# Ternary gated MLP followed by conditioned multi-head attention and GELU MLP

A Trainium2 kernel in raw Bass, and a series of changes to it. Each change is traced through the code, then its result is given.

The kernel handles 32 blocks of 128 tokens in groups of four, first through a gated MLP with ternary down weights, then through 16-head attention and a second MLP. Queries and keys are split into bf16 parts and stacked by DMA, so that one matmul per head forms the scores with the maximum already subtracted. In each attention step the tensor engine writes scores into the three bank pairs of `PAIRS` and weighted values into `AV_BANK`; the scalar engine exponentiates into `probs`, the vector engine takes maxima and normalizes, and Pool splits the maxima. Each engine runs its own program, and counting semaphores such as `b_s2`, `b_exp`, `b_av` and `b_turn` order every buffer shared between them.

## The inputs

The reference program's inputs, by name, type and shape:

~~~text
x: float32 [32, 128, 128]
cond_256: float32 [32, 32]
fside_BxS_0: float32 [32, 128]
L0_cond_norm_w: float32 [128, 32]
L0_cond_up_w: float32 [1024, 128]
L0_cond_down_w: float32 [128, 512]
L1_cond_W_t1: float32 [128, 32]
L1_cond_b_t1: float32 [128]
L1_cond_W_t2: float32 [128, 128]
L1_cond_b_t2: float32 [128]
L1_cond_W_c: float32 [768, 128]
L1_cond_b_c: float32 [768]
L1_cond_W_qkv: float32 [384, 128]
L1_cond_b_qkv: float32 [384]
L1_cond_W_o: float32 [128, 128]
L1_cond_b_o: float32 [128]
L1_cond_W_f1: float32 [512, 128]
L1_cond_b_f1: float32 [512]
L1_cond_W_f2: float32 [128, 512]
L1_cond_b_f2: float32 [128]
~~~

## The kernel

This version passes the check below. Parts that the changes do not touch are left out, as marked.

~~~python
from contextlib import ExitStack
import numpy as np
import concourse.bass as bass
from concourse import mybir
F32 = mybir.dt.float32
BF16 = mybir.dt.bfloat16
I16 = mybir.dt.int16
ALU = mybir.AluOpType
ACT = mybir.ActivationFunctionType
X_AXIS = mybir.AxisListType.X
P = 128
B = 32
D = 128
C = 32
FF = 512
FC = FF // P
NH = 16
DH = D // NH
GRP = 4
GT = GRP * P
NG = B // GRP
Q_PART = [0, 0, 0, 1, 1, 2]
K_PART = [0, 1, 2, 0, 1, 0]
HROWS = 64
SLOTS = NH // 2
STACKS = 3
LEAD = 3
VW = 32
VPITCH = 160
WINDOW = [0, 32, 80, 112]
ONES_AT = [16, 49]
PAIRS = [(1, 2), (3, 4), (5, 6)]
AV_BANK, MISC_BANK, X_BANK = 0, 7, 0
BF16_ONES = float(np.array([0x3f803f80], dtype=np.uint32).view(np.float32)[0])
ROUND = 1.5 * 2.0 ** 23
SHIFT = 2.0 ** 14
ROUND_UP = ROUND + SHIFT
LN_LAG = 7
A_STEPS = B + LN_LAG
B_AT = B + LEAD
CONST_DONE = 32
FIRST = dict(eye=P, t2=D, scale_fside=B, b_t1=1, b_t2=1)
EARLY = dict(up=2 * FF, down=FF)
LATE = dict(cw=6 * D, b_c=6, wq=D, wk=D, wv=D, wo=D, f1=FF, f2=FF, b_q=1, b_k=1, b_v=1, b_o=1,
            b_f1=FC, b_f2=1)
def columns(widths):
    at, out = 0, {}
    for name, w in widths.items():
        out[name] = (at, at + w)
        at += w
    return out, at
FIRST_AT, FIRST_W = columns(FIRST)
EARLY_AT, EARLY_W = columns(EARLY)
LATE_AT, LATE_W = columns(LATE)
EARLY_PROJ = {13: ("q", 0), 15: ("k", 0), 17: ("v", 0), 21: ("q", 1), 23: ("k", 1)}
def late_proj(b):
    name, ahead = {3: ("q", 9), 0: ("k", 8), 2: ("v", 2)}.get(b % GRP, (None, 0))
    g = (b + ahead) // GRP
    first = {"q": 2, "k": 2, "v": 1}.get(name, NG)
    return (name, g) if name and first <= g < NG else None
FRONT = {27: ("proj", 0), 28: ("res", 0), 29: ("proj", 1), 30: ("norm", 0)}
FRONT_END = {30: ("res", 1)}
def numbered():
    shared, pairs, owner = [], [], []
    def attention(b):
        on, pre = 0 <= b < B, 0 <= b + LEAD < B
        if on:
            pairs.append(("exp", b, 0))
        if pre:
            pairs.append(("max", b + LEAD, 0))
        if on:
            pairs.append(("exp", b, 1))
        if late_proj(b):
            shared.append(late_proj(b))
        if b in FRONT:
            shared.append(FRONT[b])
        if 0 <= b + LEAD - 1 < B:
            shared.append(("m", b + LEAD - 1))
        if pre:
            pairs.append(("max", b + LEAD, 1))
        if b in FRONT_END:
            shared.append(FRONT_END[b])
# ... lines 83 to 94 left out
SHARED_FILLS, FILLS, OWNER = numbered()
SHARED = {f: n for n, f in enumerate(f for f in SHARED_FILLS if f[0] not in ("proj", "res", "norm"))}
FILL_AT = {f: n for n, f in enumerate(FILLS)}
def before_fill(kind, b, r):
    n = FILL_AT[kind, b, r]
    earlier = [m for m in range(n) if OWNER[m] == OWNER[n]]
    return FILLS[earlier[-1]] if earlier else None
def build(nc, x, first, early, late, cond, out):
    x_d = x.rearrange("b t d -> t b d")
    out_d = out.rearrange("b t d -> t b d")
    with ExitStack() as ctx:
        def sb(name, shape, dt=F32):
            return ctx.enter_context(nc.sbuf_tensor(name, shape, dt))
        def sem(name):
            return ctx.enter_context(nc.semaphore(name))
        def sems(name, n):
            return [sem(f"{name}{k}") for k in range(n)]
# ... lines 112 to 116 left out
        def we(name):
            a, b = EARLY_AT[name]
            return w_early[:, a:b]
        def wf(name):
            a, b = FIRST_AT[name]
            return w_first[:, a:b]
        def wl(name):
            a, b = LATE_AT[name]
            return w_late[:, a:b]
# ... lines 126 to 161 left out
        mv = sb("mv", [P, GRP, 2])
        var_e = sb("var_e", [P, GRP])
        rstd = sb("rstd", [P, GRP])
        xn_tile = sb("xn_tile", [P, GRP, D])
        feat = sb("feat", [D, B * P])
        q_f, k_f = sb("q_f", [D, GT]), sb("k_f", [D, GT])
        q_rest, k_rest = sb("q_rest", [D, GT]), sb("k_rest", [D, GT])
        q_part, k_part = sb("q_part", [D, 3, GT], BF16), sb("k_part", [D, 3, GT], BF16)
        q_st = [sb(f"q_st{n}", [P, SLOTS, GT], BF16) for n in range(STACKS)]
        k_st = [sb(f"k_st{n}", [P, SLOTS, GT], BF16) for n in range(STACKS)]
        v_pad = sb("v_pad", [P, 2, GRP, NH // 4, VPITCH])
        mx = sb("mx", [P, 2, 2, 2, 4])
        m_rest = sb("m_rest", [P, NH])
        m_part = sb("m_part", [P, 2, 2, 4, SLOTS], BF16)
        m_T = sb("m_T", [HROWS, 2, P], BF16)
        probs = sb("probs", [P, 4, 2, 4, P])
        o_turn = sb("o_turn", [P, NH // 2, 32])
        rinv = sb("rinv", [P, NH // 2, 2])
        o_norm = sb("o_norm", [P, NH // 2, 2, DH])
        projT = sb("projT", [D, GRP, P])
        xc = sb("xc", [P, GRP, D])
        xn = sb("xn", [P, GRP, D])
        h2T = sb("h2T", [D, GT])
        g_act = sb("g_act", [P, FC, GT])
        yT = sb("yT", [D, GRP, P])
        out_t = sb("out_t", [P, GRP, D])
        psum = ctx.enter_context(nc.psum_tensor("psum", [P, 8, 512], F32))
        def bank(n):
            return psum[:, n, :]
        x_loaded = sems("x_loaded", NG)
        first_loaded, up_gate_loaded, up_val_loaded, down_loaded, late_loaded, cond_loaded = (
# ... lines 193 to 214 left out
        block = ctx.enter_context(nc.Block())
        def mm(o, w, m, start=True, stop=True, shares=False):
            return nc.tensor.matmul(o, w, m, start=start, stop=stop, skip_group_check=shares)
        def tile_cols(t, b, n=1):
            return t[:, b * D:(b + n) * D]
        def q_done(g):
            return 16 * 7 * (g // STACKS + 1) + (CONST_DONE if g % STACKS else 0)
        def k_done(g):
            return 16 * 6 * (g // STACKS + 1) + (CONST_DONE if g % STACKS else 0)
        @block.sync
        def _(sp):
            sp.dma_start(w_cond[:, :], cond).then_inc(cond_loaded, 16)
            for g in range(NG):
                if g == 2:
                    sp.dma_start(w_late[:, :], late).then_inc(late_loaded, 16)
                sp.dma_start(x_tok[:, g * GT:(g + 1) * GT], x_d[:, g * GRP:(g + 1) * GRP, :]).then_inc(x_loaded[g], 16)
            def stack_q(g, rows):
                for r in rows:
                    sp.dma_start(q_st[g % STACKS][r:P:DH, :, :], q_part[:, Q_PART[r], :]).then_inc(q_stacked[g % STACKS], 16)
            def stack_k(g, rows):
                for r in rows:
                    sp.dma_start(k_st[g % STACKS][r:P:DH, :, :], k_part[:, K_PART[r], :]).then_inc(k_stacked[g % STACKS], 16)
            def clear_max(g):
                sp.dma_start(q_st[g % STACKS][6:P:2 * DH, :, :], zero_b[:, :]).then_inc(q_stacked[g % STACKS], 16)
            def first_q(g):
                sp.wait_ge(q_cast, g + 1)
                if g >= STACKS:
                    sp.wait_ge(b_s2, 2 * GRP * (g - STACKS + 1))
                clear_max(g)
                stack_q(g, [0, 1, 2])
            def second_q_first_k(g):
                sp.wait_ge(q_step, 3 * g + 2)
                stack_q(g, [3, 4])
                sp.wait_ge(k_cast, g + 1)
                stack_k(g, [0, 3, 5])
            def third_q_second_k(g):
                sp.wait_ge(q_step, 3 * g + 3)
                stack_q(g, [5])
                sp.wait_ge(k_step, 3 * g + 2)
                stack_k(g, [1, 4])
            def third_k(g):
                sp.wait_ge(k_step, 3 * g + 3)
                stack_k(g, [2])
# ... lines 258 to 288 left out
            for g in range(NG):
                sp.wait_ge(c_out, g + 1)
                sp.dma_start(out_d[:, g * GRP:(g + 1) * GRP, :], out_t[:, :, :]).then_inc(stored, 16)
            sp.wait_ge(stored, 16 * NG)
        @block.tensor
        def _(pe):
            def scores(kind, c, r, w_st, m_st):
                pair = PAIRS[OWNER[FILL_AT[kind, c, r]]]
                t0 = c % GRP * P
                for j in range(4):
                    for f in range(2):
                        rows = slice(f * HROWS, (f + 1) * HROWS)
                        last = mm(bank(pair[f])[:, j * P:(j + 1) * P], w_st[c // GRP % STACKS][rows, 4 * r + j, t0:t0 + P],
                                  m_st[c // GRP % STACKS][rows, 4 * r + j, t0:t0 + P])
                return last
            def pair_free(kind, c, r):
                was = before_fill(kind, c, r)
                if was is None:
                    pe.wait_ge(a_gate, B)
                    pe.wait_ge(a_hid, B)
                else:
                    pe.wait_ge(b_max if was[0] == "max" else b_exp, 2 * was[1] + was[2] + 1)
            def exp_scores(b, r):
                if r == 0:
                    pe.wait_ge(m_stacked[b % 2], 16 * (b // 2 + 1))
                if (b, r) == (0, 0):
                    pe.wait_ge(a_hintT, B)
                    pe.wait_ge(a_x1, B)
                pair_free("exp", b, r)
                scores("exp", b, r, k_st, q_st).then_inc(b_s2, 1)
            def max_scores(c, r):
                if r == 0 and c % GRP == 0:
                    g = c // GRP
                    pe.wait_ge(q_stacked[g % STACKS], q_done(g))
                    pe.wait_ge(k_stacked[g % STACKS], k_done(g))
                pair_free("max", c, r)
                scores("max", c, r, q_st, k_st).then_inc(b_s, 1)
            def weigh(b, r):
                g, s = b // GRP, b % GRP
                pe.wait_ge(b_exp, 2 * b + r + 1)
                if r == 0:
                    pe.wait_ge(b_turn, b) if b else pe.wait_ge(a_h0T, B)
                    if s == 0:
                        pe.wait_ge(shared_set, SHARED["v", g] + 1)
                for f in range(2):
                    i = f + 2 * r
                    for j in range(4):
                        rows = slice(VW * j, VW * (j + 1))
                        last = mm(bank(AV_BANK)[rows, r * P:(r + 1) * P], v_pad[:, g % 2, s, j, WINDOW[i]:WINDOW[i] + VW],
                                  probs[:, (2 * b + r) % 4, f, j, :], i == 0, f == 1, True)
                last.then_inc(b_av, 1)
            def taken_out(fill):
                kind, n = fill
                if kind in ("proj", "res", "norm"):
                    pe.wait_ge({"proj": c_proj, "res": c_x2, "norm": c_h2T}[kind], n + 1)
                else:
                    pe.wait_ge(shared_set, SHARED[fill] + 1)
            def shared_free(kind, n):
                k = SHARED_FILLS.index((kind, n))
                taken_out(SHARED_FILLS[k - 1]) if k else pe.wait_ge(bias_set, 2)
            def transpose_max(c):
                pe.wait_ge(b_m, 4 * c + 4)
                shared_free("m", c)
                nc.tensor.transpose(bank(MISC_BANK).bitcast(BF16)[0:HROWS, 0:P],
                                    m_part[:, c % 2, :, :, :].rearrange("p f u h -> p (f u h)"), eye_b[:, :]).then_inc(shared_mm, 1)
            def project(name, g):
                pe.wait_ge(shared_set, SHARED["ln", GRP * g + GRP - 1] + 1)
                shared_free(name, g)
                if name == "v":
                    for s in range(GRP):
                        last = mm(bank(MISC_BANK)[:, s * D:(s + 1) * D], tile_cols(feat, GRP * g + s), wl("wv"))
                else:
                    if g == 0:
                        pe.wait_ge(perm_set, 3)
                    last = mm(bank(MISC_BANK), (wq_h if name == "q" else wk_h)[:, :], tile_cols(feat, GRP * g, GRP))
                last.then_inc(shared_mm, 1)
            def output_projection(g, n):
                pe.wait_ge(b_norm, GRP * (g + 1))
                if g:
                    pe.wait_ge(c_proj, g)
                mm(bank(n), wl("wo"), tile_cols(feat, GRP * g, GRP)).then_inc(c_proj_mm, 1)
            def residual(g, n):
                pe.wait_ge(c_proj, g + 1)
                if g:
                    pe.wait_ge(c_x2, g)
                for s in range(GRP):
                    last = nc.tensor.transpose(bank(n)[:, s * P:(s + 1) * P], projT[:, s, :], eye)
                last.then_inc(c_res_mm, 1)
            def normalized_features(g, n):
                pe.wait_ge(c_xn, g + 1)
                if g:
                    pe.wait_ge(c_h2T, g)
                for s in range(GRP):
                    last = nc.tensor.transpose(bank(n)[:, s * P:(s + 1) * P], xn[:, s, :], eye)
                last.then_inc(c_xT, 1)
            def front(kind, g):
                shared_free(kind, g)
                if kind == "proj":
                    output_projection(g, MISC_BANK)
                elif kind == "res":
                    residual(g, MISC_BANK)
                else:
                    normalized_features(g, MISC_BANK)
            def attention(b):
                on, pre = 0 <= b < B, 0 <= b + LEAD < B
                if on:
                    exp_scores(b, 0)
                if pre:
                    max_scores(b + LEAD, 0)
                if on:
                    exp_scores(b, 1)
                if 0 <= b - 1 < B:
                    weigh(b - 1, 0)
                    weigh(b - 1, 1)
                if late_proj(b):
                    project(*late_proj(b))
                if b in FRONT:
                    front(*FRONT[b])
                if 0 <= b + LEAD - 1 < B:
                    transpose_max(b + LEAD - 1)
                if pre:
                    max_scores(b + LEAD, 1)
                if b in FRONT_END:
                    front(*FRONT_END[b])
            def transpose_x(b):
                if b % GRP == 0:
                    pe.wait_ge(x_loaded[b // GRP], 16)
                if b:
                    pe.wait_ge(a_h0T, b)
                nc.tensor.transpose(bank(X_BANK)[:, 0:P], tile_cols(x_tok, b), eye).then_inc(a_xT, 1)
            pe.wait_ge(cond_loaded, 16)
            mm(bank(6)[:, 0:B], w_cond[:, B:B + D], w_cond[:, 0:B])
            mm(bank(6)[:, B:2 * B], w_cond[:, B + D:B + 2 * D], w_cond[:, 0:B]).then_inc(cond_mm, 1)
            pe.wait_ge(first_loaded, 16)
# ... lines 423 to 425 left out
            def gated_mlp(s):
                if s + 1 < B:
                    transpose_x(s + 1)
                if s < B:
                    n = s % 2
                    pe.wait_ge(a_h0T, s + 1)
                    if s == 0:
                        pe.wait_ge(up_gate_loaded, 16)
# ... lines 434 to 436 left out
                if 0 <= s - 2 < B:
                    c, n = s - 2, s % 2
                    pe.wait_ge(a_hrnd, c + 1)
                    pe.wait_ge(a_hintT, c) if c else pe.wait_ge(wternT_set, 1)
                    low = hrnd[:, n, :].bitcast(BF16).rearrange("p (f two) -> p f two", two=2)
                    for f in range(FC):
# ... lines 443 to 500 left out
                def up(f):
                    g = i - 2
                    if 0 <= g < NG:
                        if f == 0:
                            pe.wait_ge(c_h2T, g + 1)
                        if f >= 2:
                            pe.wait_ge(c_gelu[f - 2], g + 1)
                        elif g:
                            pe.wait_ge(c_gelu[f + 2], g)
                        mm(bank(2 + f % 2), wl("f1")[:, f * P:(f + 1) * P], h2T[:, :]).then_inc(c_f1_mm[f], 1)
# ... lines 511 to 539 left out
        def _(act):
# ... lines 541 to 550 left out
            def scale_x(b):
                act.wait_ge(a_xT, b + 1)
                if b == 0:
                    act.wait_ge(scale0_set, 1)
                if b >= 2:
                    act.wait_ge(a_val_mm, b - 1)
                nc.scalar.activation(h0T[:, b % 2, :], bank(X_BANK)[:, 0:P], ACT.Copy, scale=scale0[:, b:b + 1]).then_inc(a_h0T, 1)
            act.wait_ge(t2_set, 1)
            nc.scalar.activation(c_act[:, :], t2[:, :], ACT.Silu).then_inc(c_set, 1)
            nc.scalar.activation(warm[:, :], zero_c[:, :], ACT.Gelu)
            scale_x(0)
            def save_features(c):
                act.wait_ge(shared_mm, SHARED["ln", c] + 1)
                nc.scalar.activation(tile_cols(feat, c), bank(MISC_BANK)[:, 0:P], ACT.Identity,
                                     bias=mods[:, 1, c:c + 1], scale=mods[:, 0, c:c + 1]).then_inc(shared_set, 1)
            def save_projection(name, g):
                act.wait_ge(shared_mm, SHARED[name, g] + 1)
                if name == "v":
                    if g >= 2:
                        act.wait_ge(b_av, 2 * GRP * (g - 1))
                    if g == 0:
                        act.wait_ge(v_const_set, 2)
                    nc.scalar.copy(v_pad[:, g % 2, :, :, :].rearrange("p s j (i c) -> p (s j) i c", c=VPITCH // 4)[:, :, :, 0:DH],
                                   bank(MISC_BANK).rearrange("p (sj i d) -> p sj i d", i=4, d=DH)).then_inc(shared_set, 1)
                elif name == "q":
                    if g:
# ... lines 577 to 582 left out
            def gated_mlp(s):
                if s + 1 < B:
                    scale_x(s + 1)
                if s < B:
                    n = s % 2
                    act.wait_ge(a_gate_mm, s + 1)
                    if s % GRP == 0:
                        act.wait_ge(rstd0_set, s // GRP + 1)
                    if s >= 2:
                        act.wait_ge(a_hid, s - 1)
                    nc.scalar.activation(gate[:, n, :], bank(1 + n), ACT.Gelu, scale=rstd0[:, s:s + 1]).then_inc(a_gate, 1)
                if 0 <= s - 1 < B:
                    c, n = s - 1, (s - 1) % 2
                    act.wait_ge(a_qscale, c + 1)
                    if c >= 2:
                        act.wait_ge(a_hintT_mm, c - 1)
                    nc.scalar.activation(hrnd[:, n, :], hid[:, n, :], ACT.Copy, bias=ROUND_UP,
                                         scale=qscale[:, c % 4:c % 4 + 1]).then_inc(a_hrnd, 1)
                if 0 <= s - LN_LAG < B:
                    if s == LN_LAG:
                        act.wait_ge(mods_set, 6)
                    save_features(s - LN_LAG)
                if s in EARLY_PROJ:
                    if s == 13:
                        act.wait_ge(bias_set, 2)
                    save_projection(*EARLY_PROJ[s])
            def exps(b, r):
                n = 2 * b + r
                pair = PAIRS[OWNER[FILL_AT["exp", b, r]]]
                act.wait_ge(b_s2, n + 1)
                if n >= 4:
                    act.wait_ge(b_av, n - 3)
                nc.scalar.activation(probs[:, n % 4, :, :, :].rearrange("p f j q -> p (f j q)"),
                                     psum[:, pair[0]:pair[1] + 1, :].rearrange("p a b -> p (a b)"), ACT.Exp,
                                     scale=DH ** -0.5).then_inc(b_exp, 1)
            def attention(b):
                on, c = 0 <= b < B, b + LEAD - 1
                if on:
                    exps(b, 0)
                if on:
                    exps(b, 1)
                if late_proj(b):
                    save_projection(*late_proj(b))
                if 0 <= c < B:
                    act.wait_ge(shared_mm, SHARED["m", c] + 1)
                    if c >= 2:
                        act.wait_ge(m_stacked[c % 2], 16 * (c // 2))
                    nc.scalar.copy(m_T[:, c % 2, :], bank(MISC_BANK).bitcast(BF16)[0:HROWS, 0:P]).then_inc(shared_set, 1)
# ... lines 631 to 647 left out
        def _(dve):
            v = nc.vector
            v.memset(half[:, :], -0.5).then_inc(const_set, 1)
            v.memset(zero_c[:, :], 0.0).then_inc(const_set, 1)
            v.memset(eps_c[:, :], 1e-5).then_inc(const_set, 1)
            v.memset(ones[:, :], 1.0).then_inc(const_set, 1)
            v.memset(zero_b[:, :], 0.0).then_inc(const_set, 1)
# ... lines 655 to 660 left out
            dve.wait_ge(t2_mm, 1)
            v.scalar_tensor_tensor(t2[:, :], bank(MISC_BANK)[:, 0:B], wf("b_t2"), wf("scale_fside"), ALU.add, ALU.add).then_inc(t2_set, 1)
            dve.wait_ge(x_loaded[0], 16)
            for b in range(GRP):
                v.tensor_tensor_reduce(sq[:, b * D:(b + 1) * D], tile_cols(x_tok, b), tile_cols(x_tok, b), 1.0, 0.0,
                                       ALU.mult, ALU.add, ssq[:, b:b + 1]).then_inc(ssq_set, 1)
            dve.wait_ge(ssq_set, GRP)
            def mean_squares(g):
                v.tensor_scalar(ms[:, g * GRP:(g + 1) * GRP], ssq[:, g * GRP:(g + 1) * GRP], 1.0 / D, 1e-6,
                                ALU.mult, ALU.add).then_inc(ms_set, 1)
            mean_squares(0)
            v.tensor_copy(eye_b[:, :], eye).then_inc(eye_b_set, 1)
            dve.wait_ge(down_loaded, 16)
            v.tensor_reduce(w_abs[:, :], we("down"), X_AXIS, ALU.add, apply_absolute_value=True).then_inc(wabs_set, 1)
            def quantize_down():
                dve.wait_ge(wabs_mm, 1)
                v.tensor_scalar(w_step[:, :], bank(MISC_BANK)[:, B:B + 1], 1.0 / (D * FF), 1e-5, ALU.mult, ALU.max).then_inc(wstep_set, 1)
                dve.wait_ge(wstep_set, 1)
                v.reciprocal(w_inv[:, :], w_step[:, :]).then_inc(winv_set, 1)
                dve.wait_ge(winv_set, 1)
                v.tensor_scalar(w_rnd[:, :], we("down"), w_inv[:, :], ROUND, ALU.mult, ALU.add).then_inc(wrnd_set, 1)
                dve.wait_ge(wrnd_set, 1)
                v.tensor_scalar(w_int[:, :], w_rnd[:, :], -ROUND, 1.0, ALU.add, ALU.min).then_inc(wint_set, 1)
                dve.wait_ge(wint_set, 1)
                v.tensor_scalar(w_tern[:, :], w_int[:, :], -1.0, None, ALU.max).then_inc(wtern_set, 1)
            def cast_q(g):
                dve.wait_ge(shared_set, SHARED["q", g] + 1)
                if g:
                    dve.wait_ge(q_stacked[(g - 1) % STACKS], q_done(g - 1))
                    dve.wait_ge(q_step, 3 * g)
                v.tensor_copy(q_part[:, 0, :], q_f[:, :]).then_inc(q_cast, 1)
            def cast_k(g):
                dve.wait_ge(shared_set, SHARED["k", g] + 1)
                if g:
                    dve.wait_ge(k_stacked[(g - 1) % STACKS], k_done(g - 1))
                    dve.wait_ge(k_step, 3 * g)
                v.tensor_copy(k_part[:, 0, :], k_f[:, :]).then_inc(k_cast, 1)
            def gated_mlp(s):
# ... lines 699 to 712 left out
                if s < B:
# ... lines 714 to 719 left out
                    dve.wait_ge(a_hid, s + 1)
                    v.tensor_reduce(amax[:, m:m + 1], hid[:, n, :], X_AXIS, ALU.max, apply_absolute_value=True).then_inc(a_amax, 1)
                if s == 0:
                    quantize_down()
                if 0 <= s - 3 < B:
# ... lines 725 to 727 left out
                    dve.wait_ge(a_ystep, c + 1)
                    v.scalar_tensor_tensor(xs, bank(6)[:, 0:D], ystep[:, c % 8:c % 8 + 1], xs, ALU.mult, ALU.add).then_inc(a_x1, 1)
                if s < B:
                    m = s % 4
                    dve.wait_ge(a_amax, s + 1)
                    v.tensor_scalar(qstep[:, m:m + 1], amax[:, m:m + 1], 1e-5, 1.0 / 127.0, ALU.max, ALU.mult).then_inc(a_qstep, 1)
                if 0 <= s - 4 < B:
                    c = s - 4
                    dve.wait_ge(a_stats, c + 1)
                    if c >= 4 and c % 2 == 0:
                        dve.wait_ge(a_xn, c - 2)
                    v.bn_aggr(mv[:, c % 4, :], stats[:, c % 2, :]).then_inc(a_mv, 1)
                if s < B:
                    m = s % 4
# ... lines 742 to 745 left out
                if s % GRP == 1 and s // GRP + 1 < NG:
                    g = s // GRP + 1
                    dve.wait_ge(sq_set, g)
                    v.tensor_reduce(ssq[:, g * GRP:(g + 1) * GRP], sq[:, :].rearrange("p (s d) -> p s d", s=GRP), X_AXIS, ALU.add).then_inc(ssq_set, 1)
                    dve.wait_ge(ssq_set, GRP + g)
                    mean_squares(g)
                if s == 3:
                    dve.wait_ge(mods_mm, 1)
                    dve.wait_ge(late_loaded, 16)
                    for n in range(6):
                        v.tensor_scalar(mods[:, n, :], bank(MISC_BANK)[:, n * B:(n + 1) * B], wl("b_c")[:, n:n + 1], None, ALU.add).then_inc(mods_set, 1)
                if s == 5:
                    dve.wait_ge(bias_mm, 1)
                    v.tensor_copy(b_qk[:, :], bank(MISC_BANK)[:, 0:2]).then_inc(bias_set, 1)
                    v.tensor_tensor(b_ov[:, :], bank(MISC_BANK)[:, 2:3], wl("b_o"), ALU.add).then_inc(bias_set, 1)
                if s - 1 in EARLY_PROJ:
                    name, g = EARLY_PROJ[s - 1]
# ... lines 763 to 766 left out
            def maxima(c, r):
                pair = PAIRS[OWNER[FILL_AT["max", c, r]]]
                dve.wait_ge(b_s, 2 * c + r + 1)
                if c >= 2 and r == 0:
                    dve.wait_ge(b_m, 4 * (c - 1))
                v.tensor_reduce(mx[:, c % 2, :, r, :], psum[:, pair[0]:pair[1] + 1, :].rearrange("p f (j k) -> p f j k", j=4),
                                X_AXIS, ALU.max, negate=True).then_inc(b_max, 1)
            def normalize(b):
                dve.wait_ge(b_av, 2 * b + 2)
                if b:
                    dve.wait_ge(b_prod, b)
                v.transpose(o_turn[:, :, :].rearrange("p (t s) c -> p t s c", s=2),
                            bank(AV_BANK)[:, 0:2 * P].rearrange("p (s t c) -> p t s c", s=2, c=32)).then_inc(b_turn, 1)
                dve.wait_ge(b_turn, b + 1)
                v.reciprocal(rinv[:, :, :], o_turn[:, :, 16:18]).then_inc(b_rinv, 1)
                dve.wait_ge(b_rinv, b + 1)
                if b:
                    dve.wait_ge(b_norm, b)
                v.tensor_tensor(o_norm[:, :, :, :], o_turn[:, :, 0:16].rearrange("p g (e d) -> p g e d", e=2),
                                rinv[:, :, :].unsqueeze(3).to_broadcast([P, NH // 2, 2, DH]), ALU.mult).then_inc(b_prod, 1)
                dve.wait_ge(b_prod, b + 1)
                v.transpose(tile_cols(feat, b), o_norm[:, :, :, :].rearrange("p g e d -> p (g e d)")).then_inc(b_norm, 1)
            def gate_projection(g):
                dve.wait_ge(c_proj_mm, g + 1)
                for s in range(GRP):
                    last = v.tensor_scalar(projT[:, s, :], bank(7)[:, s * P:(s + 1) * P], b_ov[:, :],
                                           mods[:, 4, GRP * g + s:GRP * g + s + 1], ALU.add, ALU.mult)
                last.then_inc(c_proj, 1)
            def add_residual(g, n):
                xs = tile_cols(x_tok, GRP * g, GRP)
                dve.wait_ge(c_res_mm, g + 1)
                if g:
                    dve.wait_ge(c_xn, g)
                v.tensor_tensor(xs, bank(n), xs, ALU.add).then_inc(c_x2, 1)
            def statistics(g):
                dve.wait_ge(c_x2, g + 1)
                if g:
                    dve.wait_ge(c_xn, g)
                for s in range(GRP):
                    last = v.bn_stats(stats[:, s, :], tile_cols(x_tok, GRP * g + s))
                last.then_inc(c_stats, 1)
                dve.wait_ge(c_stats, g + 1)
                for s in range(GRP):
                    last = v.bn_aggr(mv[:, s, :], stats[:, s, :])
                last.then_inc(c_mv, 1)
            def modulate(g, n):
                dve.wait_ge(c_xT, g + 1)
                for s in range(GRP):
                    b = GRP * g + s
                    last = v.tensor_scalar(h2T[:, s * P:(s + 1) * P], bank(n)[:, s * P:(s + 1) * P],
                                           mods[:, 2, b:b + 1], mods[:, 3, b:b + 1], ALU.mult, ALU.add)
                last.then_inc(c_h2T, 1)
            def attention(b):
                if 0 <= b + LEAD < B:
                    maxima(b + LEAD, 0)
                if 0 <= b - 1 < B:
                    normalize(b - 1)
                g = (b + 8) // GRP
                if b >= 0 and b % GRP == 0 and g < NG:
                    cast_q(g)
                if b >= 0 and b % GRP == 1 and g < NG:
                    cast_k(g)
                if b == 27:
                    gate_projection(0)
                if b == 28:
                    add_residual(0, MISC_BANK)
                if 0 <= b + LEAD < B:
                    maxima(b + LEAD, 1)
                if b == 28:
                    statistics(0)
                if b == 29:
                    gate_projection(1)
                if b == 30:
                    modulate(0, MISC_BANK)
                    add_residual(1, MISC_BANK)
                    statistics(1)
# ... lines 843 to 848 left out
            def mlp(i):
# ... lines 850 to 855 left out
                if 0 <= i - 3 < NG:
                    g = i - 3
                    dve.wait_ge(c_y_mm, g + 1)
                    if g:
                        dve.wait_ge(stored, 16 * g)
                    v.tensor_tensor(out_t[:, :, :].rearrange("p a b -> p (a b)"), bank(6), tile_cols(x_tok, GRP * g, GRP), ALU.add).then_inc(c_out, 1)
                if i - 2 < NG:
                    dve.wait_ge(c_f2_mm, i - 1)
# ... lines 864 to 870 left out
        def _(pool):
            p = nc.gpsimd
            def rms(g):
                pool.wait_ge(ms_set, g + 1)
                p.tensor_tensor(rstd0[:, g * GRP:(g + 1) * GRP], ms[:, g * GRP:(g + 1) * GRP], half[:, :], ALU.pow).then_inc(rstd0_set, 1)
            def by_half(to, of):
                view = of.rearrange("p (c j r f) -> p f c r j", c=DH, j=4, r=2, f=2)
                for f in range(2):
                    last = p.tensor_copy(to[:, f * HROWS:(f + 1) * HROWS].rearrange("p (c r j) -> p c r j", c=DH, r=2), view[:, f])
                last.then_inc(perm_set, 1)
            def q_rest_first(g):
                pool.wait_ge(q_cast, g + 1)
                p.tensor_tensor(q_rest[:, :], q_f[:, :], q_part[:, 0, :], ALU.subtract).then_inc(q_step, 1)
                pool.wait_ge(q_step, 3 * g + 1)
                p.tensor_tensor(q_part[:, 1, :], q_rest[:, :], zero_c[:, :].to_broadcast([P, GT]), ALU.add).then_inc(q_step, 1)
            def q_rest_second(g):
                pool.wait_ge(q_step, 3 * g + 2)
                p.tensor_tensor(q_part[:, 2, :], q_rest[:, :], q_part[:, 1, :], ALU.subtract).then_inc(q_step, 1)
            def k_rest_first(g):
                pool.wait_ge(k_cast, g + 1)
                p.tensor_tensor(k_rest[:, :], k_f[:, :], k_part[:, 0, :], ALU.subtract).then_inc(k_step, 1)
            def k_rest_second(g):
                pool.wait_ge(k_step, 3 * g + 1)
                p.tensor_tensor(k_part[:, 1, :], k_rest[:, :], zero_c[:, :].to_broadcast([P, GT]), ALU.add).then_inc(k_step, 1)
                pool.wait_ge(k_step, 3 * g + 2)
                p.tensor_tensor(k_part[:, 2, :], k_rest[:, :], k_part[:, 1, :], ALU.subtract).then_inc(k_step, 1)
            def split_max(c):
                m, parts = mx[:, c % 2, :, :, :].rearrange("p f r j -> p f (r j)"), m_part[:, c % 2, :, :, :]
                rest = m_rest[:, :].rearrange("p (f h) -> p f h", f=2)
                pool.wait_ge(b_max, 2 * c + 2)
                if c >= 2:
                    pool.wait_ge(shared_mm, SHARED["m", c - 2] + 1)
                p.tensor_copy(parts[:, :, 0, :], m).then_inc(b_m, 1)
                pool.wait_ge(b_m, 4 * c + 1)
                p.tensor_tensor(rest, m, parts[:, :, 0, :], ALU.subtract).then_inc(b_m, 1)
                pool.wait_ge(b_m, 4 * c + 2)
                p.tensor_copy(parts[:, :, 1, :], rest).then_inc(b_m, 1)
                pool.wait_ge(b_m, 4 * c + 3)
                p.tensor_tensor(parts[:, :, 2, :], rest, parts[:, :, 1, :], ALU.subtract).then_inc(b_m, 1)
            p.memset(k_st[0][:, :, :].rearrange("p h t -> p (h t)").bitcast(F32), BF16_ONES).then_inc(stack_const_set, 1)
            p.memset(q_st[0][:, :, :].rearrange("p h t -> p (h t)").bitcast(F32), 0.0).then_inc(stack_const_set, 1)
            p.memset(v_pad[:, 1, :, :, :].rearrange("p s j c -> p (s j c)"), 0.0).then_inc(v_zero_set, 1)
            pool.wait_ge(const_set, 6)
            rms(0)
            def gated_mlp(s):
                if s % GRP == 0 and s // GRP + 1 < NG:
                    g = s // GRP + 1
                    pool.wait_ge(x_loaded[g], 16)
                    pool.wait_ge(ssq_set, GRP + g - 1)
                    xs = tile_cols(x_tok, GRP * g, GRP)
                    p.tensor_tensor(sq[:, :], xs, xs, ALU.mult).then_inc(sq_set, 1)
                if 0 <= s - 1 < B:
                    c = s - 1
                    pool.wait_ge(a_qstep, c + 1)
                    pool.wait_ge(wstep_set, 1)
                    p.tensor_tensor(ystep[:, c % 8:c % 8 + 1], qstep[:, c % 4:c % 4 + 1], w_step[:, :], ALU.mult).then_inc(a_ystep, 1)
                if s % 2 == 0 and 0 <= s - 6 < B:
                    c, n = s - 6, (s - 6) % 4
                    k = c // 2
                    pool.wait_ge(a_mv, c + 2)
                    if k >= 2:
                        pool.wait_ge(shared_mm, SHARED["ln", c - 3] + 1)
                    p.tensor_tensor(var_e[:, n:n + 2], mv[:, n:n + 2, 1], eps_c[:, :].to_broadcast([P, 2]), ALU.add).then_inc(a_var, 1)
                    pool.wait_ge(a_var, k + 1)
                    p.tensor_tensor(rstd[:, n:n + 2], var_e[:, n:n + 2], half[:, 0:2], ALU.pow).then_inc(a_rstd, 1)
                    pool.wait_ge(a_rstd, k + 1)
                    for e in range(2):
                        p.tensor_scalar(xn_tile[:, n + e, :], tile_cols(x_tok, c + e), mv[:, n + e, 0:1], rstd[:, n + e:n + e + 1],
                                        ALU.subtract, ALU.mult).then_inc(a_xn, 1)
                if s % GRP == 2 and s // GRP + 1 < NG:
                    rms(s // GRP + 1)
                if s == 3:
                    pool.wait_ge(late_loaded, 16)
                    pool.wait_ge(first_loaded, 16)
                    by_half(wq_h, wl("wq"))
                    by_half(wk_h, wl("wk"))
                    by_half(eye_h, eye)
                if s in (14, 22):
                    q_rest_first((s - 14) // 8)
                if s in (15, 23):
                    q_rest_second((s - 15) // 8)
                if s in (16, 24):
                    k_rest_first((s - 16) // 8)
                if s in (17, 25):
                    k_rest_second((s - 17) // 8)
            def attention(b):
                if 0 <= b + LEAD - 1 < B:
                    split_max(b + LEAD - 1)
                stage, g = b % GRP, (b + 8 - b % GRP) // GRP
                if b >= 0 and g < NG:
                    if stage == 0:
                        q_rest_first(g)
                    if stage == 1:
                        q_rest_second(g)
                        k_rest_first(g)
                    if stage == 2:
                        k_rest_second(g)
            for s in range(A_STEPS):
                gated_mlp(s)
                if s >= B:
                    attention(s - B_AT)
            for b in range(A_STEPS - B_AT, B):
                attention(b)
            for g in range(NG):
                xs = tile_cols(x_tok, GRP * g, GRP).rearrange("p (s d) -> p s d", s=GRP)
                pool.wait_ge(c_mv, g + 1)
                p.tensor_tensor(var_e[:, :], mv[:, :, 1], eps_c[:, :].to_broadcast([P, GRP]), ALU.add).then_inc(c_var, 1)
                if g:
                    pool.wait_ge(c_xT, g)
                p.tensor_tensor(xc[:, :, :], xs, mv[:, :, 0].unsqueeze(2).to_broadcast([P, GRP, D]), ALU.subtract).then_inc(c_xc, 1)
                pool.wait_ge(c_var, g + 1)
                p.tensor_tensor(rstd[:, :], var_e[:, :], half[:, :], ALU.pow).then_inc(c_rstd, 1)
                pool.wait_ge(c_rstd, g + 1)
                pool.wait_ge(c_xc, g + 1)
                p.tensor_tensor(xn[:, :, :], xc[:, :, :], rstd[:, :].unsqueeze(2).to_broadcast([P, GRP, D]), ALU.mult).then_inc(c_xn, 1)
def kernel(**inputs):
    import concourse.bacc as bacc
    from concourse.bass_utils import run_bass_kernel_spmd
    a = {k: np.asarray(v) for k, v in inputs.items()}
    W = lambda n: a["L1_cond_" + n]
    by_dim = lambda m: m.reshape(NH, DH, -1).transpose(1, 0, 2).reshape(D, -1)
    cols = lambda v, n=1: v.reshape(n, P).T
    wq, wk, wv = W("W_qkv").reshape(3, D, D)
    bq, bk, bv = W("b_qkv").reshape(3, D)
    f2 = W("W_f2").T.reshape(FC, P, D).transpose(1, 0, 2).reshape(P, FF)
    first = np.concatenate([np.eye(P, dtype=np.float32), W("W_t2").T, a["fside_BxS_0"].T, cols(W("b_t1")), cols(W("b_t2"))], axis=1)
    early = np.concatenate([a["L0_cond_up_w"].T, a["L0_cond_down_w"]], axis=1)
    late = np.concatenate([W("W_c").T, cols(W("b_c"), 6), by_dim(wq).T, by_dim(wk).T, wv.T, W("W_o").T, W("W_f1").T, f2,
                           by_dim(bq), by_dim(bk), cols(bv), cols(W("b_o")), cols(W("b_f1"), FC), cols(W("b_f2"))], axis=1)
    cond = np.concatenate([a["cond_256"].T, a["L0_cond_norm_w"].T, W("W_t1").T], axis=1)
    arrays = {"x": a["x"], "first": first, "early": early, "late": late, "cond": cond}
    arrays = {k: np.ascontiguousarray(v) for k, v in arrays.items()}
    nc = bacc.Bacc("TRN2", target_bir_lowering=False, num_devices=1)
    args = [nc.dram_tensor(n, v.shape, mybir.dt.from_np(v.dtype), kind="ExternalInput").ap() for n, v in arrays.items()]
    out = nc.dram_tensor("out", (B, P, D), F32, kind="ExternalOutput").ap()
    build(nc, *args, out)
    r = run_bass_kernel_spmd(nc, [arrays], core_ids=[0])
    return r.results[0]["out"]
~~~

## The check

Each version is built for the chip and then run in the instruction-level simulator with its race detector on. The run must end, and the outputs must be finite and agree with the reference within bounds. A version can fail by a data race (a PSUM bank conflict among them), a semaphore race, a deadlock, NaN or inf, wrong values, a read of memory that it has not written, or a refusal by the build. The simulator fills memory that was never written with NaN and refuses most reads of bytes that still belong to an earlier tile.

## Change 1, to the kernel above

~~~diff
--- before.py
+++ after.py
@@ -174,7 +174,7 @@
         m_rest = sb("m_rest", [P, NH])
         m_part = sb("m_part", [P, 2, 2, 4, SLOTS], BF16)
         m_T = sb("m_T", [HROWS, 2, P], BF16)
-        probs = sb("probs", [P, 4, 2, 4, P])
+        probs = sb("probs", [P, 3, 2, 4, P])
         o_turn = sb("o_turn", [P, NH // 2, 32])
         rinv = sb("rinv", [P, NH // 2, 2])
         o_norm = sb("o_norm", [P, NH // 2, 2, DH])
@@ -335,7 +335,7 @@
                     for j in range(4):
                         rows = slice(VW * j, VW * (j + 1))
                         last = mm(bank(AV_BANK)[rows, r * P:(r + 1) * P], v_pad[:, g % 2, s, j, WINDOW[i]:WINDOW[i] + VW],
-                                  probs[:, (2 * b + r) % 4, f, j, :], i == 0, f == 1, True)
+                                  probs[:, (2 * b + r) % 3, f, j, :], i == 0, f == 1, True)
                 last.then_inc(b_av, 1)
             def taken_out(fill):
                 kind, n = fill
@@ -393,17 +393,18 @@
                 on, pre = 0 <= b < B, 0 <= b + LEAD < B
                 if on:
                     exp_scores(b, 0)
+                if 0 <= b - 1 < B:
+                    weigh(b - 1, 1)
                 if pre:
                     max_scores(b + LEAD, 0)
                 if on:
                     exp_scores(b, 1)
-                if 0 <= b - 1 < B:
-                    weigh(b - 1, 0)
-                    weigh(b - 1, 1)
                 if late_proj(b):
                     project(*late_proj(b))
                 if b in FRONT:
                     front(*FRONT[b])
+                if on:
+                    weigh(b, 0)
                 if 0 <= b + LEAD - 1 < B:
                     transpose_max(b + LEAD - 1)
                 if pre:
@@ -610,9 +611,9 @@
                 n = 2 * b + r
                 pair = PAIRS[OWNER[FILL_AT["exp", b, r]]]
                 act.wait_ge(b_s2, n + 1)
-                if n >= 4:
-                    act.wait_ge(b_av, n - 3)
-                nc.scalar.activation(probs[:, n % 4, :, :, :].rearrange("p f j q -> p (f j q)"),
+                if n >= 3:
+                    act.wait_ge(b_av, n - 2)
+                nc.scalar.activation(probs[:, n % 3, :, :, :].rearrange("p f j q -> p (f j q)"),
                                      psum[:, pair[0]:pair[1] + 1, :].rearrange("p a b -> p (a b)"), ACT.Exp,
                                      scale=DH ** -0.5).then_inc(b_exp, 1)
             def attention(b):
@@ -817,10 +818,10 @@
                                            mods[:, 2, b:b + 1], mods[:, 3, b:b + 1], ALU.mult, ALU.add)
                 last.then_inc(c_h2T, 1)
             def attention(b):
+                if 0 <= b - 1 < B:
+                    normalize(b - 1)
                 if 0 <= b + LEAD < B:
                     maxima(b + LEAD, 0)
-                if 0 <= b - 1 < B:
-                    normalize(b - 1)
                 g = (b + 8) // GRP
                 if b >= 0 and b % GRP == 0 and g < NG:
                     cast_q(g)
~~~

The change cuts probs from four slots to three, issues weigh(b - 1, 1) and weigh(b, 0) at separate points of the tensor engine's step, and puts normalize ahead of the first maxima. Two things are to be checked: whether the b_av wait in exps covers the last read of the probs slot being rewritten, and whether the reordered waits among weigh, max_scores, normalize and maxima form no circle.

`exps(b, r)` fills slot `n % 3` with n = 2b + r, where number n − 3 lay before. Each `weigh` call adds one to `b_av` on the last of its eight matmuls. The calls keep the order (0,0), (0,1), (1,0) and so on, and matmuls complete in program order (the Trainium skill, "PSUM — Partial Sum Buffer"). So `act.wait_ge(b_av, n - 2)` passes only when number n − 3 has been read; for n = 3 one count frees slot 0.

In step b, `weigh(b - 1, 1)` needs `b_exp` at 2b, from `exps(b - 1, 1)`, whose `b_av` threshold 2b − 3 is met by `weigh(b - 2, 0)`. `normalize(b - 1)` needs `b_av` at 2b, from that `weigh(b - 1, 1)`. `weigh(b, 0)` needs `b_turn` at b, from that `normalize`.

`max_scores` and `exp_scores` wait through `before_fill` for a reader of an earlier fill. Even `maxima(b + LEAD, 0)`, behind `normalize(b - 1)`, needs of this tensor step only `weigh(b - 1, 1)` and its own scores, both issued before `exp_scores(b, 1)`; its `b_m` wait is met by `split_max(b + 1)`, on maxima of vector step b − 2. Every wait points backward, so no circle forms.

Verdict: it passes the check.

Result: the version passed the check.

## Change 2, on top of change 1

~~~diff
--- before.py
+++ after.py
@@ -780,11 +780,7 @@
                             bank(AV_BANK)[:, 0:2 * P].rearrange("p (s t c) -> p t s c", s=2, c=32)).then_inc(b_turn, 1)
                 dve.wait_ge(b_turn, b + 1)
                 v.reciprocal(rinv[:, :, :], o_turn[:, :, 16:18]).then_inc(b_rinv, 1)
-                dve.wait_ge(b_rinv, b + 1)
-                if b:
-                    dve.wait_ge(b_norm, b)
-                v.tensor_tensor(o_norm[:, :, :, :], o_turn[:, :, 0:16].rearrange("p g (e d) -> p g e d", e=2),
-                                rinv[:, :, :].unsqueeze(3).to_broadcast([P, NH // 2, 2, DH]), ALU.mult).then_inc(b_prod, 1)
+            def turn_back(b):
                 dve.wait_ge(b_prod, b + 1)
                 v.transpose(tile_cols(feat, b), o_norm[:, :, :, :].rearrange("p g e d -> p (g e d)")).then_inc(b_norm, 1)
             def gate_projection(g):
@@ -822,6 +818,8 @@
                     normalize(b - 1)
                 if 0 <= b + LEAD < B:
                     maxima(b + LEAD, 0)
+                if 0 <= b - 1 < B:
+                    turn_back(b - 1)
                 g = (b + 8) // GRP
                 if b >= 0 and b % GRP == 0 and g < NG:
                     cast_q(g)
@@ -954,9 +952,33 @@
                     k_rest_first((s - 16) // 8)
                 if s in (17, 25):
                     k_rest_second((s - 17) // 8)
+            def scale_output(b):
+                pool.wait_ge(b_rinv, b + 1)
+                if b:
+                    pool.wait_ge(b_norm, b)
+                p.tensor_tensor(o_norm[:, :, :, :], o_turn[:, :, 0:16].rearrange("p g (e d) -> p g e d", e=2),
+                                rinv[:, :, :].unsqueeze(3).to_broadcast([P, NH // 2, 2, DH]), ALU.mult).then_inc(b_prod, 1)
+            def layer_norm(g):
+                xs = tile_cols(x_tok, GRP * g, GRP).rearrange("p (s d) -> p s d", s=GRP)
+                pool.wait_ge(c_mv, g + 1)
+                p.tensor_tensor(var_e[:, :], mv[:, :, 1], eps_c[:, :].to_broadcast([P, GRP]), ALU.add).then_inc(c_var, 1)
+                if g:
+                    pool.wait_ge(c_xT, g)
+                p.tensor_tensor(xc[:, :, :], xs, mv[:, :, 0].unsqueeze(2).to_broadcast([P, GRP, D]), ALU.subtract).then_inc(c_xc, 1)
+                pool.wait_ge(c_var, g + 1)
+                p.tensor_tensor(rstd[:, :], var_e[:, :], half[:, :], ALU.pow).then_inc(c_rstd, 1)
+                pool.wait_ge(c_rstd, g + 1)
+                pool.wait_ge(c_xc, g + 1)
+                p.tensor_tensor(xn[:, :, :], xc[:, :, :], rstd[:, :].unsqueeze(2).to_broadcast([P, GRP, D]), ALU.mult).then_inc(c_xn, 1)
             def attention(b):
                 if 0 <= b + LEAD - 1 < B:
                     split_max(b + LEAD - 1)
+                if 0 <= b - 1 < B:
+                    scale_output(b - 1)
+                if b == 29:
+                    layer_norm(0)
+                if b == 31:
+                    layer_norm(1)
                 stage, g = b % GRP, (b + 8 - b % GRP) // GRP
                 if b >= 0 and g < NG:
                     if stage == 0:
@@ -970,20 +992,10 @@
                 gated_mlp(s)
                 if s >= B:
                     attention(s - B_AT)
-            for b in range(A_STEPS - B_AT, B):
+            for b in range(A_STEPS - B_AT, B + 1):
                 attention(b)
-            for g in range(NG):
-                xs = tile_cols(x_tok, GRP * g, GRP).rearrange("p (s d) -> p s d", s=GRP)
-                pool.wait_ge(c_mv, g + 1)
-                p.tensor_tensor(var_e[:, :], mv[:, :, 1], eps_c[:, :].to_broadcast([P, GRP]), ALU.add).then_inc(c_var, 1)
-                if g:
-                    pool.wait_ge(c_xT, g)
-                p.tensor_tensor(xc[:, :, :], xs, mv[:, :, 0].unsqueeze(2).to_broadcast([P, GRP, D]), ALU.subtract).then_inc(c_xc, 1)
-                pool.wait_ge(c_var, g + 1)
-                p.tensor_tensor(rstd[:, :], var_e[:, :], half[:, :], ALU.pow).then_inc(c_rstd, 1)
-                pool.wait_ge(c_rstd, g + 1)
-                pool.wait_ge(c_xc, g + 1)
-                p.tensor_tensor(xn[:, :, :], xc[:, :, :], rstd[:, :].unsqueeze(2).to_broadcast([P, GRP, D]), ALU.mult).then_inc(c_xn, 1)
+            for g in range(2, NG):
+                layer_norm(g)
 def kernel(**inputs):
     import concourse.bacc as bacc
     from concourse.bass_utils import run_bass_kernel_spmd
~~~

The change moves the o_norm multiplication to Pool's scale_output, splits the last transpose into turn_back, and calls layer_norm(0) and layer_norm(1) inside Pool's attention steps. Two things are to be checked: whether b_rinv, b_prod and b_norm order every access to o_turn, rinv and o_norm across both engines, and whether the waits in layer_norm depend on nothing that needs a later Pool instruction.

`normalize(b)` passes `dve.wait_ge(b_prod, b)` before it rewrites `o_turn` and then `rinv`; `scale_output(b - 1)`, the Pool reader of both, raises `b_prod` to b. `scale_output(b)` waits for `b_rinv` at b + 1, which the reciprocal raises after its own wait on `b_turn`, so both inputs are complete. It overwrites `o_norm` only after `b_norm` reaches b, when `turn_back(b - 1)` has read it, and `turn_back(b)` waits for `b_prod` at b + 1. Pool's steps run from −3 to 32, so `scale_output` covers blocks 0 to 31. All three buffers are ordered both ways. Pool reaches `scale_output(b - 1)` behind `split_max(b + 2)`, whose maxima stand in vector step b − 1, ahead of `turn_back(b - 1)`.

`layer_norm(0)`, in Pool's step 29, needs `c_mv` at 1. That is `statistics(0)` in vector step 28, behind `turn_back(27)`, fed by Pool's step 28. `layer_norm(1)`, in step 31, needs `c_mv` at 2 and `c_xT` at 1. `statistics(1)` stands in vector step 30, behind `turn_back(29)`, fed by Pool's step 30. `normalized_features(0)` in tensor step 30 needs `c_xn` at 1, from `layer_norm(0)`. Each dependence reaches an earlier Pool instruction.

Verdict: it passes the check.

Result: the version passed the check.

## Change 3, on top of change 2

~~~diff
--- before.py
+++ after.py
@@ -327,7 +327,7 @@
                 g, s = b // GRP, b % GRP
                 pe.wait_ge(b_exp, 2 * b + r + 1)
                 if r == 0:
-                    pe.wait_ge(b_turn, b) if b else pe.wait_ge(a_h0T, B)
+                    pe.wait_ge(b_norm, b) if b else pe.wait_ge(a_h0T, B)
                     if s == 0:
                         pe.wait_ge(shared_set, SHARED["v", g] + 1)
                 for f in range(2):
~~~

The change makes weigh(b, 0), for b above zero, wait for b_norm to reach b where it waited for b_turn. Two things are to be checked: whether b_norm reaching b implies that normalize has finished reading AV_BANK, and whether the path through scale_output and turn_back to that count needs nothing the tensor engine issues after weigh(b, 0).

`b_norm` reaches b when the transpose of `turn_back(b - 1)` finishes. That transpose waits for `b_prod` at b, raised by `scale_output(b - 1)`, which waits for `b_rinv` at b. The reciprocal behind that count waited for `b_turn` at b, the completion of the transpose in `normalize(b - 1)` that reads `AV_BANK`. So the new count implies the old one, and `weigh(b, 0)` writes bank 0 only after that read.

Several waits on the path lead back to the tensor engine. `maxima(b + LEAD, 0)` stands ahead of `turn_back(b - 1)` in the vector step and needs `max_scores(b + LEAD, 0)`, which the tensor engine issues before `weigh(b, 0)` in step b. `scale_output(b - 1)` stands behind `split_max(b + 2)` in Pool's step; that needs `b_max` at 2b + 6, from `maxima(b + 2, 1)` in vector step b − 1, on scores of tensor step b − 1. `normalize(b - 1)` needs `b_av` at 2b, from `weigh(b - 1, 1)`, issued early in step b.

For block 30, Pool's `layer_norm(0)` also lies on the path; it needs `c_mv` at 1, from vector step 28. Nothing later on the tensor queue is required.

Verdict: it passes the check.

Result: the version passed the check.

## Change 4, to the kernel above

~~~diff
--- before.py
+++ after.py
@@ -397,13 +397,12 @@
                     max_scores(b + LEAD, 0)
                 if on:
                     exp_scores(b, 1)
-                if 0 <= b - 1 < B:
-                    weigh(b - 1, 0)
-                    weigh(b - 1, 1)
                 if late_proj(b):
                     project(*late_proj(b))
                 if b in FRONT:
                     front(*FRONT[b])
+                if on:
+                    weigh(b, 0)
                 if 0 <= b + LEAD - 1 < B:
                     transpose_max(b + LEAD - 1)
                 if pre:
~~~

The change removes the calls of weigh(b - 1, 0) and weigh(b - 1, 1) from the tensor engine's attention step and adds weigh(b, 0) before transpose_max. Two things are to be checked: whether b_av reaches the counts that exps and normalize wait for, and whether both column ranges of AV_BANK are written for each b before normalize transposes them.

Each `weigh` call adds one to `b_av`. In the edited step b the tensor engine calls only `weigh(b, 0)`, so a block adds one count, while `normalize(b)` asks for 2 * b + 2, two per block. In step 0, `weigh(0, 0)` passes on `a_h0T` and `b_exp`, and `b_av` becomes 1. In vector step 1, `normalize(0)` waits for `b_av` at 2.

The only call that could add the second count is `weigh(1, 0)` in tensor step 1. Before its matmuls it executes `pe.wait_ge(b_turn, b)` with b = 1. `b_turn` is raised to 1 by the first transpose of `normalize(0)`, which stands behind the wait for `b_av` at 2. The vector engine holds `b_turn` at 0 and the tensor engine holds `b_av` at 1, each waiting for the other. The scalar engine then stops as well, since `transpose_max(3)` is behind `weigh(1, 0)` and the copy into `m_T` waits on `shared_mm`. `exps` for n = 2 and 3 has no `b_av` wait and is not the cause.

A second fault is that columns `P:2 * P` of `AV_BANK` lose their writer, `weigh(b, 1)`. The transpose that would read them never starts, so the deadlock is met first.

Verdict: it deadlocks.

Result: the version deadlocked.

~~~text
DeadlockException: Deadlock detected!
simulate(): machine quiescent with 42 timeline(s) still parked — deadlock:
  core 0 I-1223: parked on DeviceAcquire { device: Engine { engine: PE, component: WAIT_STAGE }, role: OTHER, parts: DeviceParts { mask: 65535, mode: 0 } }
  core 0 I-1223: parked on SemWait { wait: SyncWait { sync_type: semaphore, id: 183, ant_name: Some("b_turn"), wait_mode: sem_ge_imm, wait_value: Some(1), wait_reg: None }, receive_overhead_ns: 29 }
  core 0 I-1224: parked on DeviceAcquire { device: Engine { engine: PE, component: WAIT_STAGE }, role: OTHER, parts: DeviceParts { mask: 65535, mode: 0 } }
  core 0 I-1225: parked on DeviceAcquire { device: Engine { engine: PE, component: WAIT_STAGE }, role: OTHER, parts: DeviceParts { mask: 65535, mode: 0 } }
[cut]
~~~
